# A change to a kernel

A Trainium2 kernel in raw Bass. Each change is traced through the code before it is run; then its result is given, and at the end why.

## The inputs

From the reference program:

~~~python
kernel_name = 'mk_xattn_ffn_d1_seqx_r8_db92a5'
~~~

The reference program's inputs, by name, type and shape:

~~~text
x: float32 [8, 128, 512]
ctx_4096: float32 [8, 128, 512]
L0_xattn_Wq: float32 [512, 4096]
L0_xattn_Wk: float32 [512, 512]
L0_xattn_Wv: float32 [512, 512]
L0_xattn_Wo: float32 [4096, 512]
L0_ffn_weight: float32 [512, 512]
L0_ffn_bias: float32 [512]
L0_ffn_gate_w: float32 [8, 512]
L0_ffn_in_channel_scale: float32 [8, 512]
L0_ffn_out_channel_scale: float32 [8, 512]
~~~

## The kernel

This version passes the check below. Parts that the changes do not touch are left out, as marked.

~~~python
import concourse.bass as bass
from concourse import mybir
from contextlib import ExitStack
HI, LO = 0, 1
TERMS = ((HI, HI), (HI, LO), (LO, HI))
def xattn_ffn(nc, x, ctx, wq, wk, wv, wo, ffn_w, ffn_b, gate_w, in_cs, out_cs, out):
    fp32 = mybir.dt.float32
    f32r = mybir.dt.float32r
    ALU = mybir.AluOpType
    ACT = mybir.ActivationFunctionType
    AX = mybir.AxisListType
    P = 128
    B, T, D = x.shape
    HC = D // P
    HEADS = wq.shape[1] // P
    G = wk.shape[1] // P
    QH = 4
    QUADS = HEADS // G // QH
    KEYS = 2 * T
    KC = KEYS // P
    E = gate_w.shape[0]
    HALF = 4
    NHALF = B // HALF
    UNITS = NHALF * QH
    PRE_UNITS = 2 * B + 2 * G * NHALF
    SCALE = float(P) ** -0.5
    EPS = 1e-5
    OS = 4
    LEAD = 3
    NB = KEYS // 32
    QB = P // 32
    es = ExitStack()
    with es:
        def sb(stack, name, shape, dt=fp32):
            return stack.enter_context(nc.sbuf_tensor(name, shape, dt))
        def sem(name):
            return es.enter_context(nc.semaphore(name))
        k_park = nc.dram_tensor("k_park", (G, P, B, 2, KEYS), fp32).ap()
        v_park = nc.dram_tensor("v_park", (G, P, B, 2, KC, P), fp32).ap()
        p_park = nc.dram_tensor("p_park", (4, QB, P, KC * QH * 32), fp32).ap()
        r_park = nc.dram_tensor("r_park", (4, QB, QH, 32), fp32).ap()
        xT = sb(es, "xT", [P, 2, HC, B * T], f32r)
# ... lines 43 to 64 left out
        with ExitStack() as pre:
            wv_pair = sb(pre, "wv_pair", [P, 2, HC, D], f32r)
            craw = sb(pre, "craw", [P, B, D])
            cT = sb(pre, "cT", [P, 2, HC, B * T], f32r)
            wk_pair = sb(pre, "wk_pair", [P, 2, HC, D], f32r)
            v_stage = sb(pre, "v_stage", [P, 2, G, 2, KC, P], f32r)
            k_stage = sb(pre, "k_stage", [P, 2, HALF, 2, QB, KC, 32], f32r)
        with ExitStack() as att:
            kg = sb(att, "kg", [P, B, 2, KEYS], f32r)
            vg = sb(att, "vg", [P, B, 2, KC, P], f32r)
            qT = sb(att, "qT", [P, 2, QH, B * T], f32r)
            wo_pair = sb(att, "wo_pair", [P, 2, QH, D], f32r)
            prob = sb(att, "prob", [P, 2, 2, KEYS])
            p_turned = sb(att, "p_turned", [P, 2, NB, QH, 32])
            p_high = sb(att, "p_high", [P, QB, KC, QH * 32], f32r)
            r_all = sb(att, "r_all", [P, 2, P * QH])
            p_low = sb(att, "p_low", [P, 2, QB, KC, QH * 32], f32r)
            oT = sb(att, "oT", [P, 2, QH, T], f32r)
            gbias = sb(att, "gbias", [P, 1])
# ... lines 84 to 91 left out
        sgnT = wq_pair[:, HI]
        z_pair = wq_pair[:, LO].rearrange("p (n s) (c t) -> p n s c t", n=2, c=HC)
        bank = [es.enter_context(nc.psum_tensor(f"bank{i}", [P, 512], fp32)) for i in range(8)]
        s_bank, t_bank, proj_bank = bank[0:2], bank[2:4], bank[6:8]
        av_bank, wo_bank = bank[4], bank[5]
        router_bank = t_bank * (B // 2)
        gmin = [bank_[:, 2 * P:2 * P + 1] for bank_ in router_bank]
        gexp = [bank_[:, 3 * P:3 * P + E] for bank_ in router_bank]
        oscale_bank = [proj_bank[0]] * B
        prod_bank = [proj_bank[1]] * (B - 3) + [wo_bank, s_bank[0]]
        last_prod = [s_bank[1], av_bank]
        x_in = [sem(f"x_in{b}") for b in range(B)]
        c_in = [sem(f"c_in{b}") for b in range(B)]
        wv_in = [sem(f"wv_in{c}") for c in range(HC)]
# ... lines 106 to 114 left out
        scales_hi, scales_ready, route3_zeroed = (
            sem("scales_hi"), sem("scales_ready"), sem("route3_zeroed"))
        wv_hi, wv_lo, wk_hi, wk_lo, wq_hi, wq_lo, wo_hi, wo_lo = (
            sem(n) for n in ("wv_hi", "wv_lo", "wk_hi", "wk_lo", "wq_hi", "wq_lo", "wo_hi", "wo_lo"))
        stats_ready, mv_ready, rstd_ready, rstd_step, y_ready = (
            sem(n) for n in ("stats_ready", "mv_ready", "rstd_ready", "rstd_step", "y_ready"))
        xt_ready, xt_hi, xt_lo, ct_ready, ct_hi, ct_lo = (
            sem(n) for n in ("xt_ready", "xt_hi", "xt_lo", "ct_ready", "ct_hi", "ct_lo"))
        proj_ready, proj_hi, proj_lo = sem("proj_ready"), sem("proj_hi"), sem("proj_lo")
        first_hi, first_lo = sem("first_hi"), sem("first_lo")
        s_ready, max_ready, exp_ready, turned, p_parked, p_in, r_parked, r_in = (
            [sem(f"{n}{p}") for p in range(2)]
            for n in ("s_ready", "max_ready", "exp_ready", "turned", "p_parked", "p_in", "r_parked",
                      "r_in"))
        rsum_ready, r_ready, o_scaled = sem("rsum_ready"), sem("r_ready"), sem("o_scaled")
        p_hi, p_lo, av_ready, o_hi, o_lo, wo_ready, wo_free, acc_ready = (
            sem(n) for n in ("p_hi", "p_lo", "av_ready", "o_hi", "o_lo", "wo_ready", "wo_free",
                             "acc_ready"))
        sgn_step, sgn_ready, sgnt_ready, sgnt_copied, gatet_ready, gatet_copied = (
            sem(n) for n in ("sgn_step", "sgn_ready", "sgnt_ready", "sgnt_copied", "gatet_ready",
                             "gatet_copied"))
        yt_ready, yt_copied, logit_ready, gmin_ready, gbias_ready, gexp_ready, route_ready = (
            sem(n) for n in ("yt_ready", "yt_copied", "logit_ready", "gmin_ready", "gbias_ready",
                             "gexp_ready", "route_ready"))
        gsum_ready, grec_ready, gfac_ready = (sem(n) for n in ("gsum_ready", "grec_ready", "gfac_ready"))
        routet_ready, routet_copied, iscale_ready, oscale_ready, oscale_copied = (
            sem(n) for n in ("routet_ready", "routet_copied", "iscale_ready", "oscale_ready",
                             "oscale_copied"))
        route_hi = sem("route_hi")
        z_ready, z_hi, z_lo, ffn_ready, scaled_ready, bias_added, out_ready = (
            sem(n) for n in ("z_ready", "z_hi", "z_lo", "ffn_ready", "scaled_ready", "bias_added",
                             "out_ready"))
        half_ready, half_scaled, half_out = sem("half_ready"), sem("half_scaled"), sem("half_out")
        block = es.enter_context(nc.Block())
        def count(g, per_quad, qd, k):
            return g * (QUADS * per_quad) + (per_quad * qd + k)
        def quad_after(g, qd, k):
            return (g, qd + k) if qd + k < QUADS else (g + 1, qd + k - QUADS)
        def step_after(g, qd, t, k):
            return (g, qd, t + k) if t + k < B else (*quad_after(g, qd, 1), t + k - B)
        def pairs(g, qd, t):
            return g * (QUADS * B // 2) + (B // 2 * qd + t // 2 + 1)
        def head_cols(h):
            return slice(h * P, (h + 1) * P)
        def steps(g, qd, k):
            return g * (QUADS * B) + (B * qd + k + 1)
        def open_loop(engine, *semaphores):
            for s in semaphores:
                engine.sem_inc(s, 1)
        @block.sync
        def _(sp):
            wq_v = wq.rearrange("(c p) n -> p c n", p=P)
            wo_v = wo.rearrange("(h p) n -> p h n", p=P)
            def words(pair):
                return pair.bitcast(fp32)
            def load_x(b):
                sp.dma_start(acc[:, b, :], x[b]).then_inc(x_in[b], 16)
            def load_c(b):
                sp.dma_start(craw[:, b, :], ctx[b]).then_inc(c_in[b], 16)
            def load_wq(g, quad, c):
                cols = bass.ds(g * (QUADS * QH * P) + quad * QH * P, QH * P)
                sp.dma_start(raw_a[:, c, :], wq_v[:, c, cols]).then_inc(wq_in, 16)
            def load_wo(g, quad, h):
                head = bass.ds(g * (QUADS * QH) + quad * QH + h, 1)
                sp.dma_start(raw_b[:, h, :], wo_v[:, head, :].rearrange("p a n -> p (a n)")
                             ).then_inc(wo_in, 16)
            def load_k(g, b):
                sp.dma_start(words(kg[:, b, :, :]), k_park[g, :, b, :, :]).then_inc(k_in[b], 16)
            def load_v(g, b):
                sp.dma_start(words(vg[:, b, :, :, :]), v_park[g, :, b, :, :, :]).then_inc(v_in[b], 16)
            load_c(0)
            for c in range(HC):
                if c == 2:
                    load_x(0)
                sp.dma_start(raw_a[:, c, :], wv[c * P:(c + 1) * P, :]).then_inc(wv_in[c], 16)
            for b in range(1, B):
                load_c(b)
                load_x(b)
                if b == 4:
                    sp.dma_start(raw_b[:, :, :], wk.rearrange("(c p) n -> p c n", p=P)
                                 ).then_inc(wk_in, 16)
            sp.dma_start(gate_raw[0:E, :], gate_w).then_inc(gate_in, 16)
            sp.dma_start(bias_b[:, :], ffn_b.rearrange("(a n) -> a n", a=1).broadcast_to((P, D))
                         ).then_inc(bias_in, 16)
            for b in range(B):
                sp.wait_ge(proj_lo, 2 * b + 2)
                sp.dma_start(v_park[:, :, b].rearrange("g p s c k -> p g (s c k)"),
                             words(v_stage[:, b % 2]).rearrange("p g s c k -> p g (s c k)")
                             ).then_inc(v_parked[b % 2], 16)
                if b == 3:
                    sp.wait_ge(wv_lo, HC)
                    for c in range(HC):
                        load_wq(0, 0, c)
            sp.wait_ge(wk_lo, HC)
            for h in range(QH):
                load_wo(0, 0, h)
            sp.wait_ge(xt_ready, B)
            for part, src in enumerate((in_cs, out_cs)):
                for r in range(3):
                    sp.dma_start(y[32 * r:32 * r + E, part, :], src).then_inc(scales_in, 16)
            for u in range(G * NHALF):
                g, half = divmod(u, NHALF)
                sp.wait_ge(proj_lo, 2 * B + 2 * u + 2)
                sp.dma_start(k_park[g, :, half * HALF:(half + 1) * HALF].rearrange(
                    "p b s k -> p (b s k)"), words(k_stage[:, u % 2]).rearrange("p b s j c k -> p (b s j c k)")
                    ).then_inc(k_parked[u % 2], 16)
                if u == 2:
                    sp.wait_ge(proj_ready, 2 * B)
                    sp.wait_ge(ct_ready, B)
                    for i in range(2):
# ... lines 225 to 236 left out
            for i in range(2):
                sp.wait_ge(v_parked[i], 16 * (B // 2))
                sp.wait_ge(k_parked[i], 16 * (G * NHALF // 2))
            sp.wait_ge(proj_ready, PRE_UNITS)
            def park_p(g, qd, t):
                for p in range(2):
                    sp.wait_ge(turned[p], steps(g, qd, t + 1))
                sp.dma_start(p_park[t % 4].rearrange("i (r j) e -> (i r) (j e)", j=QB),
                             p_turned[:, t % 2].rearrange("p k h q -> p (k h q)")
                             ).then_inc(p_parked[t % 2], 16)
                sp.wait_ge(r_ready, steps(g, qd, t + 1))
                for i in range(QB):
                    sp.dma_start(r_park[t % 4, i], r_turned[32 * i:32 * i + QH, t % 2]
                                 ).then_inc(r_parked[t % 2], 16)
            def fetch_p(g, qd, t, first=False):
                sp.wait_ge(p_parked[t % 2], 16 * pairs(g, qd, t))
                if not first:
                    sp.wait_ge(av_ready, steps(g, qd, t - 1))
                sp.dma_start(words(p_low[:, t % 2]).rearrange("p i c q -> p i (c q)"),
                             p_park[t % 4].rearrange("i p e -> p i e")).then_inc(p_in[t % 2], 16)
            def fetch_r(g, qd, t, first=False):
                sp.wait_ge(r_parked[t % 2], 16 * QB * pairs(g, qd, t))
                if not first:
                    sp.wait_ge(o_scaled, steps(g, qd, t - 2))
                sp.dma_start(r_all[:, t % 2],
                             r_park[t % 4].rearrange("(a i) h q -> a (i h q)", a=1).broadcast_to((P, P * QH))
                             ).then_inc(r_in[t % 2], 16)
# ... lines 264 to 268 left out
            def step(g, qd, t, last):
# ... lines 270 to 277 left out
                if not final:
                    for h in {1: (0, 1), 5: (2,), 6: (3,)}.get(t, ()):
                        sp.wait_ge(wo_lo, count(g, QH, qd, QH))
                        load_wo(*quad_after(g, qd, 1), h)
                    ng, nqd = quad_after(g, qd, 1)
                    for c in {2: (0, 1), 3: (2,), 4: (3,)}.get(t, ()):
                        sp.wait_ge(wq_lo, count(ng, QH, nqd, QH))
                        if last:
                            sp.dma_start(raw_a[:, c, :], ffn_w[c * P:(c + 1) * P, :]).then_inc(ffn_in[c], 16)
                        else:
                            load_wq(*quad_after(g, qd, 2), c)
                if qd == QUADS - 1 and not last:
# ... lines 290 to 294 left out
            def group(g, last):
                for qd in range(QUADS):
                    for t in range(B):
                        step(g, qd, t, last)
# ... lines 299 to 309 left out
        def _(pool):
# ... lines 311 to 316 left out
            pool.affine_select(out=ident[:, :], in_=ident[:, :], compare_op=ALU.not_equal, fill=1.0,
                               base=0, pattern=[[-1, P]], channel_multiplier=1
                               ).then_inc(const_ready, 1)
            def split_lo(pair, raw, c, hi_sem, hi_count, lo_sem):
                pool.wait_ge(hi_sem, hi_count)
                nc.gpsimd.tensor_tensor(pair[:, LO, c, :], raw[:, c, :], pair[:, HI, c, :],
                                        ALU.subtract).then_inc(lo_sem, 1)
            def make_rstd(i):
                sign = 1.0 if i < B else -1.0
# ... lines 326 to 348 left out
            def bias_add(b):
                pool.wait_ge(y_ready, B + b + 1)
                nc.gpsimd.tensor_tensor(acc[:, b], acc[:, b], bias_b[:, :], ALU.add
                                        ).then_inc(bias_added, 1)
            def ffn_add(b):
                pool.wait_ge(scaled_ready, b + 1)
                pool.wait_ge(bias_added, b + 1)
                nc.gpsimd.tensor_tensor(acc[:, b], acc[:, b], oscale[:, b % OS], ALU.add
                                        ).then_inc(out_ready, 1)
            def p_rest(g, qd, t):
                pool.wait_ge(p_hi, steps(g, qd, t + 1))
                part = p_low[:, t % 2].rearrange("p i c q -> p (i c q)")
                nc.gpsimd.tensor_tensor(part, part.bitcast(fp32),
                                        p_high[:, :].rearrange("p i c q -> p (i c q)"),
                                        ALU.subtract).then_inc(p_lo, 1)
            def wq_rest(g, qd, h):
                cols = head_cols(h)
                pool.wait_ge(wq_hi, count(g, QH, qd, h + 1))
                nc.gpsimd.tensor_tensor(wq_pair[:, LO, :, cols], raw_a[:, :, cols],
                                        wq_pair[:, HI, :, cols], ALU.subtract).then_inc(wq_lo, 1)
            def wo_rest(g, qd, h):
                pool.wait_ge(wo_hi, count(g, QH, qd, h + 1))
                nc.gpsimd.tensor_tensor(wo_pair[:, LO, h, :], raw_b[:, h, :], wo_pair[:, HI, h, :],
                                        ALU.subtract).then_inc(wo_lo, 1)
            def sgn(c):
                pool.wait_ge(ffn_in[c], 16)
                if c == 0:
                    pool.wait_ge(scales_ready, 1)
                else:
                    pool.wait_ge(sgn_ready, c)
                nc.gpsimd.tensor_scalar(y[:, 0], raw_a[:, c], 0.0, None, ALU.is_lt
                                        ).then_inc(sgn_step, 1)
                pool.wait_ge(sgn_step, 2 * c + 1)
                nc.gpsimd.tensor_scalar(raw_a[:, c], raw_a[:, c], 0.0, None, ALU.is_gt
                                        ).then_inc(sgn_step, 1)
                pool.wait_ge(sgn_step, 2 * c + 2)
                nc.gpsimd.tensor_tensor(raw_a[:, c], raw_a[:, c], y[:, 0], ALU.subtract
                                        ).then_inc(sgn_ready, 1)
            def step(g, qd, t, last):
                if t == 0:
                    for h in range(QH):
                        wo_rest(g, qd, h)
                p_rest(*step_after(g, qd, t, 1))
                if t >= B - 3 and not last:
                    wq_rest(*quad_after(g, qd, 2), t - (B - 3))
                if t == 1 and not (last and qd == QUADS - 1):
                    wq_rest(*quad_after(g, qd, 1), 3)
                if last and qd == QUADS - 2 and 3 <= t < 3 + HC:
                    sgn(t - 3)
            def final_step(t):
                g, qd = G - 1, QUADS - 1
                if t + 1 < B:
                    p_rest(g, qd, t + 1)
                make_rstd(B + t - 1)
                if t >= 2:
                    bias_add(t - 2)
                if t >= 4:
                    ffn_add(t - 4)
            def group(g, last):
                for qd in range(QUADS):
                    for t in range(B):
                        if last and qd == QUADS - 1 and t > 0:
                            final_step(t)
                        else:
                            step(g, qd, t, last)
            wq_rest(0, 1, 0)
# ... lines 415 to 426 left out
            pool.wait_ge(route_ready, B)
            bias_add(B - 1)
            ffn_add(B - 3)
            ffn_add(B - 2)
        @block.scalar
        def _(act):
            open_loop(act, *exp_ready, p_hi, o_hi)
            def copy(dst, src):
                return nc.scalar.activation(dst, src, ACT.Copy)
            def split_hi(pair, raw, c, sem_):
                copy(pair[:, HI, c, :], raw[:, c, :]).then_inc(sem_, 1)
            def xt_half(b):
                act.wait_ge(xt_ready, b + 1)
                copy(xT[:, HI, :, b * T:(b + 1) * T],
                     t_bank[0][:, :].rearrange("p (c t) -> p c t", c=HC)).then_inc(xt_hi, 1)
            def ct_half(b):
                act.wait_ge(ct_ready, b + 1)
                copy(cT[:, HI, :, b * T:(b + 1) * T],
                     t_bank[1][:, :].rearrange("p (c t) -> p c t", c=HC)).then_inc(ct_hi, 1)
            for c in range(HC):
                act.wait_ge(wv_in[c], 16)
                split_hi(wv_pair, raw_a, c, wv_hi)
                if c == 0:
                    ct_half(0)
            xt_half(0)
            for b in range(B):
                if b >= 2:
                    act.wait_ge(v_parked[b % 2], 16 * (b // 2))
                for kc in range(KC):
                    n = 2 * b + kc
                    if b + 1 < B:
                        (ct_half, xt_half)[kc](b + 1)
                    act.wait_ge(proj_ready, n + 1)
                    copy(v_stage[:, b % 2, :, HI, kc, :],
                         proj_bank[n % 2][:, :].rearrange("p (g d) -> p g d", g=G)
                         ).then_inc(proj_hi, 1)
                if b == 5:
                    act.wait_ge(wk_in, 16)
                    for c in range(HC):
                        split_hi(wk_pair, raw_b, c, wk_hi)
            act.wait_ge(gatet_ready, 1)
            copy(gateT[:, :, :], t_bank[0][:, 0:HC * E].rearrange("p (c e) -> p c e", c=HC)
                 ).then_inc(gatet_copied, 1)
            act.wait_ge(wq_in, 16 * HC)
            for c in range(HC):
                split_hi(wq_pair, raw_a, c, wq_hi)
            for u in range(G * NHALF):
                if 3 <= u < 6:
                    if u == 3:
                        act.wait_ge(scales_in, 96)
                        act.wait_ge(zeroed, 2)
                    rows = slice(32 * (u - 3), 32 * (u - 3) + E)
                    copy(scales[rows], y[rows]).then_inc(scales_hi, 1)
                if u >= 2:
                    act.wait_ge(k_parked[u % 2], 16 * (u // 2))
                for kc in range(KC):
                    n = 2 * B + 2 * u + kc
                    act.wait_ge(proj_ready, n + 1)
                    copy(k_stage[:, u % 2, :, HI, :, kc, :],
                         proj_bank[n % 2][:, :].rearrange("p (b r j) -> p b j r", b=HALF, j=QB)
                         ).then_inc(proj_hi, 1)
            for i in range(2):
                act.wait_ge(v_parked[i], 16 * (B // 2))
            def q_half(g, qd, u, first=False):
                half, h = divmod(u, QH)
                act.wait_ge(proj_ready, count(g, UNITS, qd, PRE_UNITS + u + 1))
                if not first:
                    act.wait_ge(s_ready[h // 2], steps(g, qd, HALF * (half + 1) - B))
                done = 0
                if first and u == QH - 1:
                    done = T
                    nc.scalar.activation(qT[:, HI, h, 0:T], proj_bank[u % 2][:, 0:T], ACT.Copy,
                                         scale=SCALE).then_inc(first_hi, 1)
                    act.wait_ge(first_lo, 1)
                nc.scalar.activation(qT[:, HI, h, half * 512 + done:(half + 1) * 512],
                                     proj_bank[u % 2][:, done:512], ACT.Copy, scale=SCALE
                                     ).then_inc(proj_hi, 1)
            def exps(g, qd, t, p, first=False):
                act.wait_ge(max_ready[p], steps(g, qd, t + 1))
                act.wait_ge(turned[p], steps(g, qd, t))
                if not first:
                    act.wait_ge(rsum_ready, steps(g, qd, t - 1))
                for j in range(2):
                    h = 2 * p + j
                    ins = nc.scalar.activation(prob[:, p, j], s_bank[p][:, j * KEYS:(j + 1) * KEYS],
                                               ACT.Exp, bias=nmax[:, p, j:j + 1],
                                               accum_out=esum[:, t % 2, h:h + 1])
                ins.then_inc(exp_ready[p], 1)
            def p_half(g, qd, t, first=False):
                act.wait_ge(p_in[t % 2], 16 * pairs(g, qd, t))
                if not first:
                    act.wait_ge(av_ready, steps(g, qd, t))
                    act.wait_ge(p_lo, steps(g, qd, t))
                copy(p_high[:, :].rearrange("p i c q -> p (i c q)"),
                     p_low[:, t % 2].bitcast(fp32).rearrange("p i c q -> p (i c q)")).then_inc(p_hi, 1)
            def wq_half(g, qd, h):
                cols = head_cols(h)
                if h == 0:
                    act.wait_ge(wq_in, 16 * count(g, HC, qd, HC))
                act.wait_ge(proj_ready, count(g, UNITS, qd, PRE_UNITS + QH + h + 1 - UNITS))
                copy(wq_pair[:, HI, :, cols], raw_a[:, :, cols]).then_inc(wq_hi, 1)
            def wo_half(g, qd, h):
                if h == 0:
                    act.wait_ge(wo_in, 16 * count(g, QH, qd, QH))
                if h < QH - 1:
                    act.wait_ge(wo_free, count(g, QH - 1, qd, h + 1))
                else:
                    act.wait_ge(wo_ready, steps(g, qd, 0))
                split_hi(wo_pair, raw_b, h, wo_hi)
            def o_half(g, qd, t):
                act.wait_ge(o_scaled, steps(g, qd, t))
                act.wait_ge(wo_ready, steps(g, qd, t))
                copy(oT[:, HI].rearrange("p h (i q) -> p h i q", i=QB),
                     av_bank[:, :].rearrange("p (i h q) -> p h i q", i=QB, h=QH)).then_inc(o_hi, 1)
            def sgn_copy(c):
                act.wait_ge(sgnt_ready, c + 1)
                copy(sgnT[:, c, :], proj_bank[c % 2][:, :]).then_inc(sgnt_copied, 1)
            def routet_copy(b):
                act.wait_ge(routet_ready, b + 1)
                act.wait_ge(oscale_ready, b)
                copy(routeT[:, :], router_bank[b][:, 0:T]).then_inc(routet_copied, 1)
            def oscale_copy(b):
                act.wait_ge(oscale_ready, b + 1)
                if b >= OS:
                    act.wait_ge(out_ready, b - OS + 1)
                act.wait_ge(gfac_ready, b + 1)
                nc.scalar.activation(oscale[:, b % OS], oscale_bank[b][:, :], ACT.Copy,
                                     scale=gfac[:, b:b + 1]).then_inc(oscale_copied, 1)
            def z_half(b):
                act.wait_ge(z_ready, b + 1)
                if b >= 2:
                    act.wait_ge(ffn_ready, b - 1)
                copy(z_pair[:, b % 2, HI], router_bank[b][:, :].rearrange("p (c t) -> p c t", c=HC)
                     ).then_inc(z_hi, 1)
            def yt_copy(b):
                act.wait_ge(yt_ready, b + 1)
                if b >= 2:
                    act.wait_ge(z_ready, b - 1)
                    act.wait_ge(logit_ready, b - 1)
                copy(yT[:, b % 2], router_bank[b][:, :].rearrange("p (c t) -> p c t", c=HC)
                     ).then_inc(yt_copied, 1)
            def gate_exp(b):
                act.wait_ge(gbias_ready, b + 1)
                nc.scalar.activation(gexp[b], router_bank[b][:, 0:E], ACT.Exp, bias=gbias[:, :],
                                     scale=rstd[:, B + b:B + b + 1]).then_inc(gexp_ready, 1)
# ... lines 572 to 592 left out
            def ffn_norm(b):
                i = B + b
                if b == 0:
                    act.wait_ge(sgn_ready, HC)
                elif b >= 2:
                    act.wait_ge(yt_ready, b - 1)
                act.wait_ge(mv_ready, i + 1)
                nc.scalar.activation(y[:, i % 2], acc[:, b, :], ACT.Identity, bias=mv[:, i, 0:1],
                                     scale=-1.0).then_inc(y_ready, 1)
# ... lines 602 to 626 left out
            def group(g, last):
                for qd in range(QUADS):
                    for t in range(B):
                        if last and qd == QUADS - 1 and t > 0:
                            final_step(t)
                        else:
                            step(g, qd, t, last)
            for u in range(QH):
# ... lines 635 to 661 left out
        @block.vector
        def _(dve):
            open_loop(dve, *max_ready, rsum_ready, r_ready, *turned, o_lo, acc_ready)
            def subtract(dst, a, b):
                return nc.vector.tensor_tensor(dst, a, b, ALU.subtract)
            def layer_stats(i, b):
                nc.vector.bn_stats(stats[:, i % 2], acc[:, b, :]).then_inc(stats_ready, 1)
                dve.wait_ge(stats_ready, i + 1)
                nc.vector.bn_aggr(mv[:, i], stats[:, i % 2]).then_inc(mv_ready, 1)
            def layer_norm(i, b):
                dve.wait_ge(rstd_ready, 2 * i + 2)
                nc.vector.tensor_scalar(y[:, i % 2], acc[:, b, :], mv[:, i, 0:1], rstd[:, i:i + 1],
                                        ALU.subtract, ALU.mult).then_inc(y_ready, 1)
            def xt_rest(b):
                dve.wait_ge(xt_hi, b + 1)
                part = xT[:, :, :, b * T:(b + 1) * T]
                subtract(part[:, LO], t_bank[0][:, :].rearrange("p (c t) -> p c t", c=HC),
                         part[:, HI]).then_inc(xt_lo, 1)
            def ct_rest(b):
                dve.wait_ge(ct_hi, b + 1)
                part = cT[:, :, :, b * T:(b + 1) * T]
                subtract(part[:, LO], t_bank[1][:, :].rearrange("p (c t) -> p c t", c=HC),
                         part[:, HI]).then_inc(ct_lo, 1)
            ct_rest(0)
            dve.wait_ge(x_in[0], 16)
            layer_stats(0, 0)
            for c in range(HC):
                dve.wait_ge(wv_hi, c + 1)
                subtract(wv_pair[:, LO, c, :], raw_a[:, c, :], wv_pair[:, HI, c, :]
                         ).then_inc(wv_lo, 1)
            layer_norm(0, 0)
            dve.wait_ge(x_in[1], 16)
            layer_stats(1, 1)
            xt_rest(0)
            layer_norm(1, 1)
            for b in range(B):
                for kc in range(KC):
                    n = 2 * b + kc
                    if b + 1 < B:
                        (ct_rest, xt_rest)[kc](b + 1)
                    if b + 2 < B:
                        if kc == 0:
                            dve.wait_ge(x_in[b + 2], 16)
                            layer_stats(b + 2, b + 2)
                        else:
                            dve.wait_ge(xt_ready, b + 1)
                            layer_norm(b + 2, b + 2)
                    dve.wait_ge(proj_hi, n + 1)
                    subtract(v_stage[:, b % 2, :, LO, kc, :],
                             proj_bank[n % 2][:, :].rearrange("p (g d) -> p g d", g=G),
                             v_stage[:, b % 2, :, HI, kc, :]).then_inc(proj_lo, 1)
            for u in range(G * NHALF):
                if u == 6:
                    dve.wait_ge(scales_hi, 3)
                    subtract(scales[32:32 + E], y[32:32 + E], scales[32:32 + E]).then_inc(scales_ready, 1)
                for kc in range(KC):
                    n = 2 * B + 2 * u + kc
                    dve.wait_ge(proj_hi, n + 1)
                    subtract(k_stage[:, u % 2, :, LO, :, kc, :],
                             proj_bank[n % 2][:, :].rearrange("p (b r j) -> p b j r", b=HALF, j=QB),
                             k_stage[:, u % 2, :, HI, :, kc, :]).then_inc(proj_lo, 1)
            def q_rest(g, qd, u, first=False):
                half, h = divmod(u, QH)
                done = 0
                if first and u == QH - 1:
                    done = T
                    dve.wait_ge(first_hi, 1)
                    nc.vector.scalar_tensor_tensor(qT[:, LO, h, 0:T], proj_bank[u % 2][:, 0:T], SCALE,
                                                   qT[:, HI, h, 0:T], ALU.mult, ALU.subtract
                                                   ).then_inc(first_lo, 1)
                dve.wait_ge(proj_hi, count(g, UNITS, qd, PRE_UNITS + u + 1))
                cols = slice(half * 512 + done, (half + 1) * 512)
                nc.vector.scalar_tensor_tensor(qT[:, LO, h, cols], proj_bank[u % 2][:, done:512], SCALE,
                                               qT[:, HI, h, cols], ALU.mult, ALU.subtract
                                               ).then_inc(proj_lo, 1)
            def row_max(g, qd, t, p):
                dve.wait_ge(s_ready[p], steps(g, qd, t + 1))
                nc.vector.tensor_reduce(nmax[:, p], s_bank[p][:, :].rearrange(
                    "p (h k) -> p h k", h=2), AX.X, ALU.max, negate=True).then_inc(max_ready[p], 1)
            def row_recip(g, qd, t, first=False):
                for p in range(2):
                    dve.wait_ge(exp_ready[p], steps(g, qd, t + 1))
                nc.vector.reciprocal(rsum[:, t % 2, 0:QH], esum[:, t % 2]).then_inc(rsum_ready, 1)
                dve.wait_ge(rsum_ready, steps(g, qd, t + 1))
                if not first:
                    dve.wait_ge(r_parked[t % 2], 16 * QB * (pairs(g, qd, t) - 1))
                nc.vector.transpose(r_turned[:, t % 2], rsum[:, t % 2]).then_inc(r_ready, 1)
            def turn(g, qd, t, p, first=False):
                dve.wait_ge(exp_ready[p], steps(g, qd, t + 1))
                if not first:
                    dve.wait_ge(p_parked[t % 2], 16 * pairs(g, qd, t) - 16)
                nc.vector.transpose(
                    p_turned[:, t % 2, :, 2 * p:2 * p + 2, :].rearrange("p k h q -> p h k q"),
                    prob[:, p].rearrange("p h (k e) -> p h k e", e=32)).then_inc(turned[p], 1)
            def accumulate(g, qd, t):
                dve.wait_ge(wo_ready, steps(g, qd, t + 1))
                nc.vector.tensor_tensor(acc[:, t], wo_bank[:, :], acc[:, t], ALU.add
                                        ).then_inc(acc_ready, 1)
            def o_scale(g, qd, t):
                dve.wait_ge(av_ready, steps(g, qd, t + 1))
                dve.wait_ge(r_in[t % 2], 16 * pairs(g, qd, t))
                nc.vector.tensor_tensor(av_bank[:, :], av_bank[:, :], r_all[:, t % 2], ALU.mult
                                        ).then_inc(o_scaled, 1)
            def o_rest(g, qd, t):
                dve.wait_ge(o_hi, steps(g, qd, t + 1))
                subtract(oT[:, LO].rearrange("p h (i q) -> p h i q", i=QB),
                         av_bank[:, :].rearrange("p (i h q) -> p h i q", i=QB, h=QH),
                         oT[:, HI].rearrange("p h (i q) -> p h i q", i=QB)).then_inc(o_lo, 1)
            def ffn_stats(b):
                dve.wait_ge(acc_ready, steps(G - 1, QUADS - 1, b + 1))
                layer_stats(B + b, b)
            def z_make(b):
                dve.wait_ge(iscale_ready, b + 1)
                nc.vector.tensor_tensor(router_bank[b][:, :], router_bank[b][:, :],
                                        yT[:, b % 2].rearrange("p c t -> p (c t)"), ALU.mult
                                        ).then_inc(z_ready, 1)
            def z_rest(b):
                dve.wait_ge(z_hi, b + 1)
                subtract(z_pair[:, b % 2, LO],
                         router_bank[b][:, :].rearrange("p (c t) -> p c t", c=HC),
                         z_pair[:, b % 2, HI]).then_inc(z_lo, 1)
            def gate_max(b):
                dve.wait_ge(logit_ready, b + 1)
                nc.vector.tensor_reduce(gmin[b], router_bank[b][:, 0:E], AX.X, ALU.min
                                        ).then_inc(gmin_ready, 1)
                dve.wait_ge(gmin_ready, b + 1)
                dve.wait_ge(rstd_ready, 2 * (B + b) + 2)
                if b >= 1:
                    dve.wait_ge(gexp_ready, b)
                nc.vector.tensor_scalar(gbias[:, :], gmin[b], rstd[:, B + b:B + b + 1], -1.0, ALU.mult,
                                        ALU.mult).then_inc(gbias_ready, 1)
            def gate_route(b):
                dve.wait_ge(gexp_ready, b + 1)
                if b >= 1:
                    dve.wait_ge(routet_ready, b)
                blocks = route3[:, :].bitcast(f32r).rearrange("p (r e) -> p r e", r=4)
                nc.vector.tensor_scalar(blocks[:, 0:2, 0:E],
                                        gexp[b].unsqueeze(1).to_broadcast([P, 2, E]),
                                        1.0, None, ALU.mult).then_inc(route_hi, 1)
                nc.vector.tensor_reduce(gsum[:, :], gexp[b], AX.X, ALU.add).then_inc(gsum_ready, 1)
                dve.wait_ge(route_hi, b + 1)
                subtract(blocks[:, 2, 0:E], gexp[b], blocks[:, 0, 0:E]).then_inc(route_ready, 1)
            def gate_factor(b):
                dve.wait_ge(gsum_ready, b + 1)
                nc.vector.reciprocal(grec[:, :], gsum[:, :]).then_inc(grec_ready, 1)
                dve.wait_ge(grec_ready, b + 1)
                nc.vector.tensor_scalar(gfac[:, b:b + 1], grec[:, :], grec[:, :],
                                        rstd[:, B + b:B + b + 1], ALU.mult, ALU.mult
                                        ).then_inc(gfac_ready, 1)
            def ffn_scale(b):
                dve.wait_ge(ffn_ready, b + 1)
                dve.wait_ge(oscale_copied, b + 1)
                nc.vector.tensor_tensor(oscale[:, b % OS], prod_bank[b][:, :], oscale[:, b % OS], ALU.mult
                                        ).then_inc(scaled_ready, 1)
            def last_out(b, i):
                cols = slice(i * (D // 2), (i + 1) * (D // 2))
                dve.wait_ge(half_ready, i + 1)
                dve.wait_ge(oscale_copied, b + 1)
                product = last_prod[i][:, 0:D // 2]
                nc.vector.tensor_tensor(product, product, oscale[:, b % OS, cols], ALU.mult
                                        ).then_inc(half_scaled, 1)
                dve.wait_ge(half_scaled, i + 1)
                dve.wait_ge(bias_added, B)
                nc.vector.tensor_tensor(acc[:, b, cols], product, acc[:, b, cols], ALU.add
                                        ).then_inc(half_out, 1)
# ... lines 827 to 839 left out
            def final_step(t):
                g, qd = G - 1, QUADS - 1
                if t + LEAD < B:
# ... lines 843 to 853 left out
                    if t == 1:
                        ffn_stats(t - 1)
                else:
                    z_make(t - 3)
                    accumulate(g, qd, t - 1)
# ... lines 859 to 877 left out
            def group(g, last):
                for qd in range(QUADS):
                    if last and qd == QUADS - 1:
                        dve.wait_ge(route3_zeroed, 1)
                    for t in range(B):
                        if last and qd == QUADS - 1 and t > 0:
                            final_step(t)
                        else:
                            step(g, qd, t, last)
            dve.wait_ge(zeroed, 3)
# ... lines 888 to 920 left out
        def _(pe):
            open_loop(pe, *s_ready, av_ready, wo_ready)
            pe.sem_inc(wo_free, QH - 1)
            def product(dst, left, right, chunks, landing=None, ahead={}):
                n = 0
                for i, (a, b) in enumerate(((HI, HI), (LO, HI), (HI, LO))):
                    if i in ahead:
                        ahead[i]()
                    for c in range(chunks):
                        if landing and i != 1:
                            pe.wait_ge(landing[b], c + 1)
                        last = nc.tensor.matmul(dst, left(a, c), right(b, c), start=(n == 0),
                                                stop=(n == 3 * chunks - 1))
                        n += 1
                return last
            def xt_transpose(b):
                pe.wait_ge(y_ready, b + 1)
                pe.wait_ge(xt_lo, b)
                for c in range(HC):
                    last = nc.tensor.transpose(t_bank[0][:, c * T:(c + 1) * T],
                                               y[:, b % 2, c * P:(c + 1) * P], ident[:, :])
                last.then_inc(xt_ready, 1)
            def ct_transpose(b):
                pe.wait_ge(c_in[b], 16)
                pe.wait_ge(ct_lo, b)
                for c in range(HC):
                    last = nc.tensor.transpose(t_bank[1][:, c * T:(c + 1) * T],
                                               craw[:, b, c * P:(c + 1) * P], ident[:, :])
                last.then_inc(ct_ready, 1)
            pe.wait_ge(const_ready, 2)
            ct_transpose(0)
            for b in range(B):
                for kc, (src, lo_sem) in enumerate(((cT, ct_lo), (xT, xt_lo))):
                    n = 2 * b + kc
                    if n < 2:
                        pe.wait_ge((ct_hi, xt_hi)[n], 1)
                    else:
                        pe.wait_ge(lo_sem, b + 1)
                    if n >= 2:
                        pe.wait_ge(proj_lo, n - 1)
                    product(proj_bank[n % 2][:, :],
                            lambda s, c: src[:, s, c, b * T:(b + 1) * T],
                            lambda s, c: wv_pair[:, s, c, :], HC,
                            (wv_hi, wv_lo) if n == 0 else None,
                            {0: {1: lambda: pe.wait_ge(ct_lo, 1)},
                             1: {1: lambda: pe.wait_ge(xt_lo, 1)}}.get(n, {})
                            ).then_inc(proj_ready, 1)
                    if n == 0:
                        xt_transpose(0)
                    if b + 1 < B:
                        (ct_transpose, xt_transpose)[kc](b + 1)
            pe.wait_ge(gate_in, 16)
            pe.wait_ge(xt_lo, B)
            for c in range(HC):
                last = nc.tensor.matmul(t_bank[0][:, c * E:(c + 1) * E],
                                        gate_raw[0:E, c * P:(c + 1) * P], ident[0:E, 0:E],
                                        start=True, stop=True)
            last.then_inc(gatet_ready, 1)
            pe.wait_ge(wk_lo, HC)
            for u in range(G * NHALF):
                g, half = divmod(u, NHALF)
                for kc, src in enumerate((cT, xT)):
                    n = 2 * B + 2 * u + kc
                    pe.wait_ge(proj_lo, n - 1)
                    product(proj_bank[n % 2][:, :],
                            lambda s, c: wk_pair[:, s, c, g * P:(g + 1) * P],
                            lambda s, c: src[:, s, c, half * 512:(half + 1) * 512], HC
                            ).then_inc(proj_ready, 1)
            def q_unit(g, qd, u, first=False):
                half, h = divmod(u, QH)
                if half == 0:
                    pe.wait_ge(wq_lo, count(g, QH, qd, QH if first else h + 1))
                pe.wait_ge(proj_lo, count(g, UNITS, qd, PRE_UNITS + u - 1))
                product(proj_bank[u % 2][:, :],
                        lambda s, c: wq_pair[:, s, c, h * P:(h + 1) * P],
                        lambda s, c: xT[:, s, c, half * 512:(half + 1) * 512], HC
                        ).then_inc(proj_ready, 1)
            def scores(g, qd, t, p):
                if g == 0 and qd == 0 and t == 0 and p == 1:
                    pe.wait_ge(proj_lo, PRE_UNITS + QH - 1)
                    pe.wait_ge(first_lo, 1)
                elif t % HALF == 0:
                    pe.wait_ge(proj_lo, count(g, UNITS, qd, PRE_UNITS + QH * (t // HALF) + 2 * p + 2))
                if qd == 0 and p == 0:
                    pe.wait_ge(k_in[t], 16 * (g + 1))
                pe.wait_ge(exp_ready[p], steps(g, qd, t))
                for j in range(2):
                    h = 2 * p + j
                    last = product(s_bank[p][:, j * KEYS:(j + 1) * KEYS],
                                   lambda s, c: qT[:, s, h, t * T:(t + 1) * T],
                                   lambda s, c: kg[:, t, s, :], 1)
                last.then_inc(s_ready[p], 1)
            def attend(g, qd, t):
# ... lines 1014 to 1017 left out
                pe.wait_ge(p_hi, steps(g, qd, t + 1))
                for vs, ps in ((HI, p_high), (LO, p_high), (HI, p_low[:, t % 2])):
                    if n == 2 * KC:
                        pe.wait_ge(p_lo, steps(g, qd, t + 1))
                    for kc in range(KC):
                        last = nc.tensor.matmul(av_bank[:, :], vg[:, t, vs, kc, :], ps[:, :, kc, :],
                                                start=(n == 0), stop=(n == 3 * KC - 1))
                        n += 1
                last.then_inc(av_ready, 1)
# ... lines 1027 to 1043 left out
            def sgn_transpose(c):
                pe.wait_ge(sgn_ready, HC)
                if c >= 2:
                    pe.wait_ge(sgnt_copied, c - 1)
                else:
                    pe.wait_ge(proj_lo, count(G - 1, UNITS, QUADS - 1, PRE_UNITS + UNITS))
                for r in range(HC):
                    last = nc.tensor.transpose(proj_bank[c % 2][:, r * P:(r + 1) * P],
                                               raw_a[:, r, c * P:(c + 1) * P], ident[:, :])
                last.then_inc(sgnt_ready, 1)
            def y_transpose(b):
                pe.wait_ge(y_ready, B + b + 1)
                if b >= 2:
                    pe.wait_ge(z_lo, b - 1)
                for c in range(HC):
                    last = nc.tensor.transpose(router_bank[b][:, c * T:(c + 1) * T],
                                               y[:, b % 2, c * P:(c + 1) * P], ident[:, :])
                last.then_inc(yt_ready, 1)
            def logits(b):
                pe.wait_ge(yt_copied, b + 1)
                for c in range(HC):
                    last = nc.tensor.matmul(router_bank[b][:, 0:E], yT[:, b % 2, c, :],
                                            gateT[:, c, :], start=(c == 0), stop=(c == HC - 1))
                last.then_inc(logit_ready, 1)
            def route_transpose(b):
                pe.wait_ge(route_ready, b + 1)
                nc.tensor.transpose(router_bank[b][:, 0:T], route3[:, :], ident[:, :]
                                    ).then_inc(routet_ready, 1)
            def channel_scales(b):
# ... lines 1073 to 1082 left out
                nc.tensor.matmul(oscale_bank[b][:, :], routeT[:, :], scales[:, 1, :], start=True,
                                 stop=True).then_inc(oscale_ready, 1)
            def ffn_product(b, parts=(HI, LO)):
                for s in parts:
                    if s == LO:
# ... lines 1088 to 1150 left out
            def group(g, last):
                for qd in range(QUADS):
                    for t in range(B):
                        if last and qd == QUADS - 1 and t > 0:
                            final_step(t)
                        else:
                            step(g, qd, t, last)
# ... lines 1158 to 1182 left out
_INS = ["x", "ctx_4096", "L0_xattn_Wq", "L0_xattn_Wk", "L0_xattn_Wv", "L0_xattn_Wo", "L0_ffn_weight",
        "L0_ffn_bias", "L0_ffn_gate_w", "L0_ffn_in_channel_scale", "L0_ffn_out_channel_scale"]
def kernel(**inputs):
# ... lines 1186 to 1190 left out
    for name in _INS:
        a = np.ascontiguousarray(inputs[name])
        arrays[f"in_{name}"] = a
        args.append(nc.dram_tensor(f"in_{name}", a.shape, mybir.dt.from_np(a.dtype),
                                   kind="ExternalInput").ap())
    args.append(nc.dram_tensor("out_y", arrays["in_x"].shape, mybir.dt.float32,
# ... lines 1197 to 1201 left out
~~~

## The check

Each version is built for the chip and then run in the instruction-level simulator with its race detector on. The run must end, and the outputs must be finite and agree with the reference within bounds. A version can fail by a data race, a semaphore race, a deadlock, NaN or inf, wrong values, a read of memory that it has not written, or a refusal by the build. The simulator fills memory that was never written with NaN and refuses most reads of bytes that still belong to an earlier tile.

## Change 1, to the kernel above

~~~diff
--- before.py
+++ after.py
@@ -145,6 +145,8 @@
             sem(n) for n in ("z_ready", "z_hi", "z_lo", "ffn_ready", "scaled_ready", "bias_added",
                              "out_ready"))
         half_ready, half_scaled, half_out = sem("half_ready"), sem("half_scaled"), sem("half_out")
+        v_units = [(0, 0), (1, 0), (0, 1), (1, 1)] + [(b, kc) for b in range(2, B) for kc in range(KC)]
+        position = {unit: n for n, unit in enumerate(v_units)}
         block = es.enter_context(nc.Block())
         def count(g, per_quad, qd, k):
             return g * (QUADS * per_quad) + (per_quad * qd + k)
@@ -184,10 +186,11 @@
                 sp.dma_start(words(vg[:, b, :, :, :]), v_park[g, :, b, :, :, :]).then_inc(v_in[b], 16)
             load_c(0)
             for c in range(HC):
-                if c == 2:
-                    load_x(0)
                 sp.dma_start(raw_a[:, c, :], wv[c * P:(c + 1) * P, :]).then_inc(wv_in[c], 16)
-            for b in range(1, B):
+            load_c(1)
+            load_x(0)
+            load_x(1)
+            for b in range(2, B):
                 load_c(b)
                 load_x(b)
                 if b == 4:
@@ -197,7 +200,7 @@
             sp.dma_start(bias_b[:, :], ffn_b.rearrange("(a n) -> a n", a=1).broadcast_to((P, D))
                          ).then_inc(bias_in, 16)
             for b in range(B):
-                sp.wait_ge(proj_lo, 2 * b + 2)
+                sp.wait_ge(proj_lo, max(position[b, kc] for kc in range(KC)) + 1)
                 sp.dma_start(v_park[:, :, b].rearrange("g p s c k -> p g (s c k)"),
                              words(v_stage[:, b % 2]).rearrange("p g s c k -> p g (s c k)")
                              ).then_inc(v_parked[b % 2], 16)
@@ -448,19 +451,17 @@
                 split_hi(wv_pair, raw_a, c, wv_hi)
                 if c == 0:
                     ct_half(0)
-            xt_half(0)
-            for b in range(B):
-                if b >= 2:
+            ct_half(1)
+            for n, (b, kc) in enumerate(v_units):
+                if kc == 0 and b >= 2:
                     act.wait_ge(v_parked[b % 2], 16 * (b // 2))
-                for kc in range(KC):
-                    n = 2 * b + kc
-                    if b + 1 < B:
-                        (ct_half, xt_half)[kc](b + 1)
-                    act.wait_ge(proj_ready, n + 1)
-                    copy(v_stage[:, b % 2, :, HI, kc, :],
-                         proj_bank[n % 2][:, :].rearrange("p (g d) -> p g d", g=G)
-                         ).then_inc(proj_hi, 1)
-                if b == 5:
+                if n + 2 < len(v_units):
+                    nb, nkc = v_units[n + 2]
+                    (ct_half, xt_half)[nkc](nb)
+                act.wait_ge(proj_ready, n + 1)
+                copy(v_stage[:, b % 2, :, HI, kc, :],
+                     proj_bank[n % 2][:, :].rearrange("p (g d) -> p g d", g=G)).then_inc(proj_hi, 1)
+                if (b, kc) == (5, 1):
                     act.wait_ge(wk_in, 16)
                     for c in range(HC):
                         split_hi(wk_pair, raw_b, c, wk_hi)
@@ -683,33 +684,35 @@
                 subtract(part[:, LO], t_bank[1][:, :].rearrange("p (c t) -> p c t", c=HC),
                          part[:, HI]).then_inc(ct_lo, 1)
             ct_rest(0)
-            dve.wait_ge(x_in[0], 16)
-            layer_stats(0, 0)
             for c in range(HC):
                 dve.wait_ge(wv_hi, c + 1)
                 subtract(wv_pair[:, LO, c, :], raw_a[:, c, :], wv_pair[:, HI, c, :]
                          ).then_inc(wv_lo, 1)
+                if c == 1:
+                    dve.wait_ge(x_in[0], 16)
+                    layer_stats(0, 0)
+            ct_rest(1)
             layer_norm(0, 0)
             dve.wait_ge(x_in[1], 16)
             layer_stats(1, 1)
-            xt_rest(0)
-            layer_norm(1, 1)
-            for b in range(B):
-                for kc in range(KC):
-                    n = 2 * b + kc
-                    if b + 1 < B:
-                        (ct_rest, xt_rest)[kc](b + 1)
-                    if b + 2 < B:
-                        if kc == 0:
-                            dve.wait_ge(x_in[b + 2], 16)
-                            layer_stats(b + 2, b + 2)
-                        else:
-                            dve.wait_ge(xt_ready, b + 1)
-                            layer_norm(b + 2, b + 2)
-                    dve.wait_ge(proj_hi, n + 1)
-                    subtract(v_stage[:, b % 2, :, LO, kc, :],
-                             proj_bank[n % 2][:, :].rearrange("p (g d) -> p g d", g=G),
-                             v_stage[:, b % 2, :, HI, kc, :]).then_inc(proj_lo, 1)
+            for n, (b, kc) in enumerate(v_units):
+                if n + 2 < len(v_units):
+                    nb, nkc = v_units[n + 2]
+                    (ct_rest, xt_rest)[nkc](nb)
+                if n == 0:
+                    layer_norm(1, 1)
+                row = n // 2 + 2
+                if row < B:
+                    if n % 2 == 0:
+                        dve.wait_ge(x_in[row], 16)
+                        layer_stats(row, row)
+                    else:
+                        dve.wait_ge(xt_ready, row - 1)
+                        layer_norm(row, row)
+                dve.wait_ge(proj_hi, n + 1)
+                subtract(v_stage[:, b % 2, :, LO, kc, :],
+                         proj_bank[n % 2][:, :].rearrange("p (g d) -> p g d", g=G),
+                         v_stage[:, b % 2, :, HI, kc, :]).then_inc(proj_lo, 1)
             for u in range(G * NHALF):
                 if u == 6:
                     dve.wait_ge(scales_hi, 3)
@@ -949,26 +952,24 @@
                 last.then_inc(ct_ready, 1)
             pe.wait_ge(const_ready, 2)
             ct_transpose(0)
-            for b in range(B):
-                for kc, (src, lo_sem) in enumerate(((cT, ct_lo), (xT, xt_lo))):
-                    n = 2 * b + kc
-                    if n < 2:
-                        pe.wait_ge((ct_hi, xt_hi)[n], 1)
-                    else:
-                        pe.wait_ge(lo_sem, b + 1)
-                    if n >= 2:
-                        pe.wait_ge(proj_lo, n - 1)
-                    product(proj_bank[n % 2][:, :],
-                            lambda s, c: src[:, s, c, b * T:(b + 1) * T],
-                            lambda s, c: wv_pair[:, s, c, :], HC,
-                            (wv_hi, wv_lo) if n == 0 else None,
-                            {0: {1: lambda: pe.wait_ge(ct_lo, 1)},
-                             1: {1: lambda: pe.wait_ge(xt_lo, 1)}}.get(n, {})
-                            ).then_inc(proj_ready, 1)
-                    if n == 0:
-                        xt_transpose(0)
-                    if b + 1 < B:
-                        (ct_transpose, xt_transpose)[kc](b + 1)
+            for n, (b, kc) in enumerate(v_units):
+                src, lo_sem = ((cT, ct_lo), (xT, xt_lo))[kc]
+                if n == 0:
+                    pe.wait_ge(ct_hi, 1)
+                else:
+                    pe.wait_ge(lo_sem, b + 1)
+                if n >= 2:
+                    pe.wait_ge(proj_lo, n - 1)
+                product(proj_bank[n % 2][:, :],
+                        lambda s, c: src[:, s, c, b * T:(b + 1) * T],
+                        lambda s, c: wv_pair[:, s, c, :], HC,
+                        (wv_hi, wv_lo) if n == 0 else None,
+                        {1: lambda: pe.wait_ge(ct_lo, 1), 2: lambda: ct_transpose(1)}
+                        if n == 0 else {}
+                        ).then_inc(proj_ready, 1)
+                if n + 2 < len(v_units):
+                    nb, nkc = v_units[n + 2]
+                    (ct_transpose, xt_transpose)[nkc](nb)
             pe.wait_ge(gate_in, 16)
             pe.wait_ge(xt_lo, B)
             for c in range(HC):
~~~

### Trace

1. The diff, hunk by hunk.
 - Names: `v_units` (an order of V units) and its inverse `position`.
 - SP loads: wv, then `load_c(1)`, `load_x(0)`, `load_x(1)`, then the loop from b=2. Touches `craw`, `acc`, `c_in`, `x_in`.
 - SP parking: the count on `proj_lo` before each `v_park` store.
 - ACT: `ct_half(1)` comes early, and one loop runs over `v_units`. Touches `cT`, `xT`, `v_stage`, `ct_hi`, `xt_hi`, `proj_hi`.
 - DVE: `layer_stats(0, 0)` moves inside the wv loop, `ct_rest(1)` comes early, rows come from `n // 2 + 2`. Touches `stats`, `mv`, `y`, `ct_lo`, `xt_lo`, `proj_lo`.
 - PE: one loop, with `ct_transpose(1)` inside unit 0's product. Touches `t_bank` (banks 2, 3) and `proj_bank` (banks 6, 7).

2. Sizes. `QH = 4` with `proj_bank` split by `half * 512` gives 512 = 4T, so T=128. KEYS=256, KC=2, and HC=4 from the 512-wide bank views. B=8 fits the name, `b == 5` and NHALF. `v_units` is (0,0),(1,0),(0,1),(1,1),(2,0),(2,1),…,(7,1), 16 entries. Positions are 0,1,2,3,4,5,…,15, and from b=2 position[b,kc]=2b+kc as before. The names are defined before `block`, so every engine's function sees them.

3. SP loads. Each x row and c row has its own semaphore and its own slice of `acc` or `craw`, so issue order carries no correctness. b==4 still falls in `range(2, B)`, so wk is loaded. No wait stands among these loads, so `x_in[0]` arriving later only delays.

4. PE, first trips. `ct_transpose(0)` waits `c_in[0]`.
 - n=0: `ct_hi>=1`; HI·HI chunks wait `wv_hi`; `ct_lo>=1` before the LO·HI pass; then `ahead[2]` issues `ct_transpose(1)` (waits `c_in[1]`, `ct_lo>=1`), and the last pass waits `wv_lo` 1 to 4. `proj_ready`=1. Then v_units[2]=(0,1): `xt_transpose(0)`, `y_ready>=1`.
 - n=1 (1,0): `ct_lo>=2`, bank 7, `proj_ready`=2; then `xt_transpose(1)`: `y_ready>=2`, `xt_lo>=1`.
 - n=2 (0,1): `xt_lo>=1`, `proj_lo>=1`, bank 6; then `ct_transpose(2)`: `ct_lo>=2`.
 - n=3 (1,1): `xt_lo>=2`, `proj_lo>=2`; then `xt_transpose(2)`: `y_ready>=3`, `xt_lo>=2`.

 Every transpose index rises by one per semaphore, so `ct_ready` and `xt_ready` count as their readers expect.

5. Does the transpose inside an open accumulation group harm it? Unit 0 accumulates in `proj_bank[0]`, bank 6; `ct_transpose(1)` writes `t_bank[1]`, bank 3. The Trainium skill's PSUM page states that a first matmul clears written-bits only within the 2 KiB bank it writes. Bank 6's bits survive, so the third pass adds as intended.

6. Is bank 3 free at that point? `ct_half(0)` read it and incremented `ct_hi`; `ct_rest(0)` waited `ct_hi>=1` and incremented `ct_lo` on completion; the transpose waits `ct_lo>=1`. Both readers are behind it. The same argument with `ct_lo>=b` and `xt_lo>=b` holds for later rows in banks 3 and 2.

7. Removed waits on PE. The old n=1 waited `xt_hi` and, in its ahead, `xt_lo>=1`. Now n=1 reads cT row 1, covered in full by `ct_lo>=2` (DVE's subtract followed ACT's `ct_hi` 2). xT row 0 is read at n=2 behind `xt_lo>=1`. `wv_pair` for n=1 needs all wv_hi and wv_lo: unit 0 waited both to 4 on the same queue.

8. ACT order against PE. ACT: wv halves with `ct_half(0)` after c=0, then `ct_half(1)` on `ct_ready>=2`. PE reaches `ct_transpose(1)` after needing four `wv_hi`, all earlier on ACT, and `ct_lo>=1`, which DVE gives first. No cycle there. n=0: `xt_half(0)`, then `proj_ready>=1`, copy to slot 0. n=1: `xt_half(1)`, then `proj_ready>=2`, copy to slot 1. n=2: `ct_half(2)`, `proj_ready>=3`. PE issues product n and then the transpose for n+2, and ACT takes that transpose before copy n; PE's transpose does not need copy n, so this is consistent.

9. DVE order. `ct_rest(0)`; wv subtracts with `layer_stats(0,0)` after c=1; `ct_rest(1)` on `ct_hi>=2`; `layer_norm(0,0)`; `layer_stats(1,1)`. Could `ct_rest(1)` ahead of `layer_norm(0,0)` lock? It needs PE's `ct_transpose(1)`, which precedes the first `y_ready` wait on PE, so no.
 n=0: `xt_rest(0)`, `layer_norm(1,1)` (y_ready 2), stats row 2, `proj_hi>=1`, `proj_lo`=1. n=1: `xt_rest(1)` needs `xt_transpose(1)`, whose `y_ready>=2` and `xt_lo>=1` were both given in n=0. Then `xt_ready>=1`, `layer_norm(2,2)`. n=3: `xt_rest(2)` needs y_ready 3, given at n=1.

10. Middle and last trips. n=9: `xt_rest(5)` needs y_ready 6, from row 5 at n=7; then row 6 is normalised. n=11: `xt_rest(6)` needs y_ready 7, from n=9; row 7 after `xt_ready>=6`. n=13: `xt_rest(7)` needs y_ready 8, from n=11. n=14, 15 have no n+2, matching on all three engines. Rows stop at 7.

11. Reuse of `y` and `stats`. Row r writes `y[:, r%2]` last read by transpose r-2, done when `xt_ready>=r-1`; the code waits exactly `row - 1`. Row 1 uses a fresh slot. The order stats 0, norm 0, stats 1, norm 1, stats 2, … is unchanged, and norm i's `rstd_ready>=2i+2` precedes stats i+2. `make_rstd` is partly left out, so its inner waits are not judged; its visible consumer order is the same.

12. `proj_bank` reuse: n=2 waits `proj_lo>=1`, n=4 waits `proj_lo>=3`. DVE's subtract n-2 ran after ACT's `proj_hi`, so both readers are finished. The wk loop starts at n=16 with `proj_lo>=15`, parity unbroken.

13. `v_stage` and the parking store. b=0: max(0,2)+1=3; b=1: max(1,3)+1=4; b=2: 6; b=7: 16. At `proj_lo`=3, units 0 and 2 are whole in slot 0, HI included through DVE's `proj_hi` wait. A count of 2 would have been too early, and the new expression avoids it. Slot reuse: n=4 waits `v_parked[0]>=16`, n=6 waits `v_parked[1]>=16`; kc=1 follows on ACT, and DVE's LO half follows through `proj_hi`. Is there a lock at n=4? SP's b=0 store needs only `proj_lo` 3, from DVE n=2 and ACT n=2. Successive stores on one `v_parked` semaphore are therefore ordered too.

14. Raw buffers. `load_wq` into `raw_a` still follows `proj_lo>=8` and `wv_lo>=4`. The wk split runs after unit (5,1)=11, its old place. Pool's partly hidden prelude sees the same counts in the same order.

15. Weighing. The riskiest new access is `ct_transpose(1)` writing bank 3 inside unit 0's group; `pe.wait_ge(ct_lo, b)` and the separate bank close it. Next is the parking of slots 0 and 1, closed by the `max(position…) + 1` count. No race, cycle or stale read appears in the printed lines. The forecast is that it passes.

Verdict before the run: it passes the check (chance of passing: 93 in 100).

### Result

The version passed the check.

## Why change 1 passed

A near version deadlocked:

~~~text
DeadlockException: Deadlock detected!
simulate(): machine quiescent with 20 timeline(s) still parked — deadlock:
  core 0 I-1342: parked on SemWait { wait: SyncWait { sync_type: semaphore, id: 165, ant_name: Some("mv_ready"), wait_mode: sem_ge_imm, wait_value: Some(4), wait_reg: None }, receive_overhead_ns: 35 }
  core 0 I-1835: parked on SemWait { wait: SyncWait { sync_type: semaphore, id: 169, ant_name: Some("xt_ready"), wait_mode: sem_ge_imm, wait_value: Some(3), wait_reg: None }, receive_overhead_ns: 8 }
[cut]
~~~

From that version to this one:

~~~diff
--- before.py
+++ after.py
@@ -702,6 +702,6 @@
                 if n == 0:
                     layer_norm(1, 1)
-                row = n // 2 + 1
-                if n >= 2 and row < B:
+                row = n // 2 + 2
+                if row < B:
                     if n % 2 == 0:
                         dve.wait_ge(x_in[row], 16)
~~~

The place most easily broken is the row schedule on DVE. At n=3, `v_units[5]` is (2,1), so DVE first calls `xt_rest(2)`, which waits `xt_hi` 3. ACT gives that after `xt_ready` 3, and PE's `xt_transpose(2)` gives that after `y_ready` 3, so row 2 must already be normalised. With `row = n // 2 + 2`, row 2 gets its stats at n=0 and its norm at n=1, two trips earlier. The pattern holds on: row 7 is normalised at n=11 and `xt_rest(7)` stands at n=13.

The near version's `row = n // 2 + 1` with `n >= 2` put `layer_norm(2, 2)` at n=3, behind `xt_rest(2)` on the same in-order queue. DVE then waits for ACT, ACT for PE, and PE for DVE's own later instruction. The message fits: the wait on `xt_ready` 3 is likely ACT's `xt_half(2)`. The wait on `mv_ready` 4 is likely Pool's `make_rstd` for row 3, whose stats were due at n=4; its body is left out.

The deciding rule comes from the code: a semaphore's increment must not stand behind a wait that depends on it. A chip run is not run.

The trace in hindsight. The forecast was right. Step 9 decided it, with "n=3: `xt_rest(2)` needs y_ready 3, given at n=1", and step 10 carried the count to `xt_rest(7)`. No step's conclusion is found false; step 2 takes the 4 in 512 = 4T from `QH`, where the rows in a half are counted by `HALF`, which is also 4. Step 15 named `ct_transpose(1)` and the parking count as riskiest and left out the row schedule, the place where the near version broke; steps 9 and 10 had closed that place. Step 11 left the inner waits of `make_rstd` unjudged, and step 14 relied on Pool's partly left-out prelude. The pass settles for the simulator that neither hidden part hangs or races there.

To carry over. When units are reordered in a pipeline across in-order engines, check for each trip that the row a wait needs was produced earlier on the same queue, not later in that trip.
